# W2 weight streaming in an LSTM-plus-adapter kernel: completion semaphores and load pacing on the sync queue, with the matching waits on the tensor engine

A Trainium2 kernel in raw Bass, reviewed for correctness before it was run.

## The reference

~~~python
import numpy as np
import jax
import jax.numpy as jnp
def _softmax(x, axis=-1):
    return jax.nn.softmax(x, axis=axis)
def _gelu(x):
    return jax.nn.gelu(x, approximate=True)
def _silu(x):
    return jax.nn.silu(x)
def _sigmoid(x):
    return jax.nn.sigmoid(x)
def _layernorm(x, axis=-1, eps=1e-05):
    m = jnp.mean(x, axis=axis, keepdims=True)
    v = jnp.var(x, axis=axis, keepdims=True)
    return (x - m) / jnp.sqrt(v + eps)
def _scatter_add(tgt, idx, src, axis=0):
    return tgt.at[idx].add(src)
def _segment_sum(src, seg, n):
    return jax.ops.segment_sum(src, seg, n)
kernel_name = 'mk_cond_resid_d2_seqx_r4_f5b6bb'
def setup_inputs(seed: int=0):
    np.random.seed(seed)
    _w = jnp.asarray
    def _rec_inputs():
        import jax
        import jax.numpy as jnp
        _rk = jax.random.key(seed)
        x = -0.000125 + 0.9999 * jax.random.normal(jax.random.fold_in(_rk, 1), (16, 256, 256), jnp.float32)
        _lenS = 256 - jax.random.randint(jax.random.fold_in(_rk, 7), (16,), 0, max(1, 256 // 4) + 1, jnp.int32)
        _lenS2 = 256 - jax.random.randint(jax.random.fold_in(_rk, 8), (16,), 0, max(1, 256 // 4) + 1, jnp.int32)
        cond_1024 = -0.00493535 + 1.00056 * jax.random.normal(jax.random.fold_in(_rk, 11), (16, 256), jnp.float32)
        return (x, cond_1024)
    x, cond_1024 = _rec_inputs()
    def _L0_cond_setup():
        import jax, jax.numpy as jnp
        import numpy as np
        import math
        D = 256
        H = 256
        key = jax.random.key(seed)
        k1, k2, k3, k4 = jax.random.split(key, 4)
        x = jax.random.normal(k1, (64, 128, D), dtype=jnp.float32)
        h0 = jax.random.normal(k2, (64, H), dtype=jnp.float32)
        Wx = jax.random.normal(k3, (D, 4 * H), dtype=jnp.float32) / math.sqrt(D)
        Wh = jax.random.normal(k4, (H, 4 * H), dtype=jnp.float32) / math.sqrt(H)
        b = jnp.zeros((4 * H,), dtype=jnp.float32)
        return {'x': x, 'h0': h0, 'Wx': Wx, 'Wh': Wh, 'b': b}
    _L0_cond_all = _L0_cond_setup()
    _L0_cond_in = {k: v for k, v in _L0_cond_all.items() if k in ('Wx', 'Wh', 'b')}
    del _L0_cond_all
    def _L1_cond_setup():
        import jax, jax.numpy as jnp
        import numpy as np
        RANK = 8
        LN_EPS = 1e-05
        key = jax.random.key(seed)
        ks = jax.random.split(key, 8)
        B, T, D = (16, 256, 256)
        A = 256
        I = 256
        OUT = D * RANK * 4
        s = 0.02
        return {'x': jax.random.normal(ks[0], (B, T, D), jnp.float32), 'ada_emb': jax.random.normal(ks[1], (B, A), jnp.float32), 'base_up': jax.random.normal(ks[2], (D, D), jnp.float32) * s, 'base_down': jax.random.normal(ks[3], (D, D), jnp.float32) * s, 'ln_gamma': jnp.ones((A,), jnp.float32), 'ln_beta': jnp.zeros((A,), jnp.float32), 'W1': jax.random.normal(ks[4], (A, I), jnp.float32) / np.sqrt(A), 'bias1': jnp.zeros((I,), jnp.float32), 'W2': jax.random.normal(ks[5], (I, OUT), jnp.float32) / np.sqrt(I), 'bias2': jnp.zeros((OUT,), jnp.float32)}
    _L1_cond_all = _L1_cond_setup()
    _L1_cond_in = {k: v for k, v in _L1_cond_all.items() if k in ('base_up', 'base_down', 'ln_gamma', 'ln_beta', 'W1', 'bias1', 'W2', 'bias2')}
    del _L1_cond_all
    return {'x': x, 'cond_1024': cond_1024, 'L0_cond_Wx': _L0_cond_in['Wx'], 'L0_cond_Wh': _L0_cond_in['Wh'], 'L0_cond_b': _L0_cond_in['b'], 'L1_cond_base_up': _L1_cond_in['base_up'], 'L1_cond_base_down': _L1_cond_in['base_down'], 'L1_cond_ln_gamma': _L1_cond_in['ln_gamma'], 'L1_cond_ln_beta': _L1_cond_in['ln_beta'], 'L1_cond_W1': _L1_cond_in['W1'], 'L1_cond_bias1': _L1_cond_in['bias1'], 'L1_cond_W2': _L1_cond_in['W2'], 'L1_cond_bias2': _L1_cond_in['bias2']}
def reference(x, cond_1024, L0_cond_Wx, L0_cond_Wh, L0_cond_b, L1_cond_base_up, L1_cond_base_down, L1_cond_ln_gamma, L1_cond_ln_beta, L1_cond_W1, L1_cond_bias1, L1_cond_W2, L1_cond_bias2):
    import jax
    import jax.numpy as jnp
    def _L0_cond_ref(x, h0, Wx, Wh, b):
        import jax, jax.numpy as jnp
        import numpy as np
        import math
        D = 256
        H = 256
        xz = jnp.einsum('ntd,dk->ntk', x, Wx) + b
        c0 = jnp.zeros_like(h0)
        def step(carry, xz_t):
            prev_h, prev_c = carry
            z = xz_t + prev_h @ Wh
            ai, af, ao, ag = jnp.split(z, 4, axis=1)
            i = jax.nn.sigmoid(ai)
            f = jax.nn.sigmoid(af)
            o = jax.nn.sigmoid(ao)
            g = jnp.tanh(ag)
            next_c = f * prev_c + i * g
            next_h = o * jnp.tanh(next_c)
            return ((next_h, next_c), next_h)
        _, hs = jax.lax.scan(step, (h0, c0), jnp.swapaxes(xz, 0, 1))
        return jnp.swapaxes(hs, 0, 1)
    def _L1_cond_ref(x, ada_emb, base_up, base_down, ln_gamma, ln_beta, W1, bias1, W2, bias2):
        import jax, jax.numpy as jnp
        import numpy as np
        RANK = 8
        LN_EPS = 1e-05
        B, T, D = x.shape
        R = RANK
        mu = jnp.mean(ada_emb, axis=-1, keepdims=True)
        var = jnp.mean(jnp.square(ada_emb - mu), axis=-1, keepdims=True)
        c = (ada_emb - mu) / jnp.sqrt(var + LN_EPS) * ln_gamma + ln_beta
        h = jax.nn.gelu(c @ W1 + bias1, approximate=False)
        w = h @ W2 + bias2
        a1, b1, a2, b2 = [t.reshape(B, D, R) for t in jnp.split(w, 4, axis=-1)]
        u = jnp.einsum('btd,bdr->btr', x, a2)
        mid = jnp.einsum('btd,dl->btl', x, base_down) + jnp.einsum('btr,blr->btl', u, b2)
        mid = jax.nn.gelu(mid, approximate=False)
        v = jnp.einsum('blr,btl->btr', b1, mid)
        out = jnp.einsum('btl,kl->btk', mid, base_up) + jnp.einsum('bkr,btr->btk', a1, v)
        return x + out
    x = x + _L0_cond_ref(x, cond_1024, L0_cond_Wx, L0_cond_Wh, L0_cond_b)
    x = x + _L1_cond_ref(x, cond_1024, L1_cond_base_up, L1_cond_base_down, L1_cond_ln_gamma, L1_cond_ln_beta, L1_cond_W1, L1_cond_bias1, L1_cond_W2, L1_cond_bias2)
    return x
_drawn_inputs = setup_inputs
def setup_inputs(seed=0):
    import zlib
    import numpy as np
    out = dict(_drawn_inputs(seed))
    spreads = {'L0_cond_b': (0.0, 0.1),
     'L1_cond_ln_gamma': (1.0, 0.2),
     'L1_cond_ln_beta': (0.0, 0.1),
     'L1_cond_bias1': (0.0, 0.1),
     'L1_cond_bias2': (0.0, 0.1)}
    factors = {'L1_cond_base_up': 4.036, 'L1_cond_base_down': 3.93}
    for name, (base, spread) in spreads.items():
        noise = np.random.default_rng([zlib.crc32(name.encode()), seed]).standard_normal(out[name].shape)
        drawn = base * np.exp(spread * noise) if base else spread * noise
        out[name] = jnp.asarray(drawn.astype(out[name].dtype))
    for name, factor in factors.items():
        out[name] = (out[name] * factor).astype(out[name].dtype)
    return out
~~~

## The kernel before

This version failed with a semaphore race:

~~~text
SemaphoreRace: SP (I-94) waits for semaphore $125 w2_loaded2_0 >= 16, which can be met by SP (I-91) (incremented it to 16) and also by SP (I-92) (incremented it to 32): on hardware the wait may pass after either.
~~~

Parts that the change does not touch are left out, as marked.

~~~python
from contextlib import ExitStack
import concourse.bass as bass
from concourse import mybir
F32 = mybir.dt.float32
ALU = mybir.AluOpType
ACT = mybir.ActivationFunctionType
AX = mybir.AxisListType
B, T, D, H = 16, 256, 256, 256
G = 4
P = 128
NQ, NM, C = 4, 2, 32
TB = 8
NBLK = T // TB
RANK = 8
GC = 3 * C
OC = NM * C
ZW = NM * GC + OC
OG = NM
XQ = NQ
XW = G * H // XQ
LN_EPS = 1e-5
QUARTERS = (2, 1, 3, 0)
W_FIRST = 9
W_COLS = D * RANK // NQ
W_HALF = W_COLS // 2
EARLY = 2
W_PLACED = 16 * NQ
N_PIECES = 8
PIECES = ((0, 0, 0, 2, 2, 4, 5, 7, 8), (0, 1, 2, 3, 4, 5, 6, 7, 8), (0, 1, 2, 3, 4, 5, 6, 7, 8))
EVACUATE_AT = (1, 3, 5, 7)
N_X = 4
WARM_UP = 6
def lstm_adapter(nc, x, cond, Wx, Wh, b, base_up, base_down, gamma, beta, W1, bias1, W2, bias2, out):
    ctx = ExitStack()
    with ctx:
        def sb(name, shape):
            return ctx.enter_context(nc.sbuf_tensor(name, shape, F32))
        def psum(name):
            return ctx.enter_context(nc.psum_tensor(name, [P, 512], F32))
        def sem(name):
            return ctx.enter_context(nc.semaphore(name))
        ident = sb("ident", [P, P])
        zeros = sb("zeros", [P, P])
        rows_of = {n: sb(f"row_{n}", [P, P]) for n in (2, 4)}
        gelu_0 = sb("gelu_0", [1, 1])
        own_row = sb("own_row", [P, B])
        neg_half = sb("neg_half", [B, 1])
        b_pad = sb("b_pad", [P, G * H])
        wx = sb("wx", [P, NM, G * H])
        wh = sb("wh", [P, NM, G * H])
        b_all = sb("b_all", [P, G * H])
        down = sb("down", [P, NM, D])
        up_raw = sb("up_raw", [P, NM, D])
        up_t = sb("up_t", [P, 2, D])
        a1_t = sb("a1_t", [P, D])
        b2_t = sb("b2_t", [P, D])
        b1_w = sb("b1_w", [P, 2, P])
        a2_w = sb("a2_w", [P, NM, P])
        c_in = sb("c_in", [B, D])
        c_gamma = sb("c_gamma", [B, D])
        c_beta = sb("c_beta", [B, D])
        c_mid = sb("c_mid", [B, D])
        c_sq = sb("c_sq", [B, D])
        c_norm = sb("c_norm", [B, D])
        c_stat = sb("c_stat", [B, 5])
        c_t = sb("c_t", [P, 2, B])
        w1 = sb("w1", [P, 2, D])
        b1_col = sb("b1_col", [P, 2])
        hid = sb("hid", [P, 2, B])
        w2_tiles = [sb(f"w2_{n}", [P, 2, D * RANK]) for n in range(3)]
        w2 = {q: w2_tiles[n % 3] for n, q in enumerate(QUARTERS)}
        bias_pad = sb("bias_pad", [P, 4, W_COLS])
        row_of_quadrant = sb("row_of_quadrant", [P, NQ, B])
        w_bias = sb("w_bias", [P, 4, W_COLS])
        w_nat = [sb(f"w_nat{i}", [P, RANK, W_COLS // RANK]) for i in range(2)]
        w_tmp = sb("w_tmp", [P, 2, D])
        x_nat = [sb(f"x_nat{i}", [P, D]) for i in range(2)]
        x_t = [sb(f"x_t{i}", [P, NM, P]) for i in range(N_X)]
        proj = [sb(f"proj{i}", [P, G * H]) for i in range(2)]
        seed = [sb(f"seed{i}", [P, TB, ZW]) for i in range(2)]
        h_first = sb("h_first", [P, NM, B])
        gates_both = [sb(f"gates{i}", [P, NM, 4 * B]) for i in range(2)]
        gates = [[g[:, m, :] for m in range(NM)] for g in gates_both]
        gate_o = sb("gate_o", [P, NM * B])
        prod_both = sb("prod", [P, NM, 2 * B])
        prod = [prod_both[:, m, :] for m in range(NM)]
        h_t = [sb(f"h_t{i}", [P, NM, TB, 32]) for i in range(2)]
        xp = [sb(f"xp{i}", [P, NM, P]) for i in range(2)]
        xp_early = [sb(f"xp_early{i}", [P, NM, P]) for i in range(EARLY)]
        lanes = range(2)
        u_own = [sb(f"u_own{i}", [P, P]) for i in lanes]
        v_own = [sb(f"v_own{i}", [P, P]) for i in lanes]
        act_t = [sb(f"act_t{i}", [P, 2, P]) for i in lanes]
        y_t = sb("y_t", [P, NM, P])
        y_nat = [[sb(f"y_nat{lane}_{i}", [P, D]) for i in range(2)] for lane in lanes]
        z_bank = [psum(f"z{m}") for m in range(NM)]
        o_bank = psum("z_o")
        aux = psum("aux")
        out_bank = psum("out_bank")
        x_bank = [psum(f"x_bank{i}") for i in range(2)]
        tanc_bank = psum("tanc")
        tanc = [tanc_bank[:, 0:B], o_bank[:, 2 * OC:2 * OC + B]]
        cell = [tanc_bank[:, B:2 * B], z_bank[1][:, 2 * GC:2 * GC + B]]
        zt = [z_bank[m][:, GC:2 * GC] for m in range(NM)]
        zt_o = o_bank[:, OC:2 * OC]
        mid_bank, up_bank = (aux, x_bank[0]), (out_bank, x_bank[1])
        consts_made = sem("consts_made")
        b_zeroed, rows_zeroed, rows_made = sem("b_zeroed"), sem("rows_zeroed"), sem("rows_made")
        zeroed = sem("zeroed")
        w_loaded = {n: sem(f"{n}_loaded") for n in
                    ("wx_g", "wx_if", "wx_o", "wh_g", "wh_if", "wh_o", "b", "down", "up", "ln", "cond", "w1")}
        w2_loaded = [[sem(f"w2_loaded{q}_{i}") for i in range(NQ)] for q in range(4)]
        bias_zeroed, bias_loaded, bias_rows_made = sem("bias_zeroed"), sem("bias_loaded"), sem("bias_rows_made")
        bias_psum, bias_ready = sem("bias_psum"), sem("bias_ready")
        w_placed = [sem(f"w_placed{q}") for q in range(4)]
        wx_ready, wh_ready = sem("wx_ready"), sem("wh_ready")
        b_psum = sem("b_psum")
        b_ready = sem("b_ready")
        bits_set = sem("bits_set")
        seeds_zeroed = sem("seeds_zeroed")
        h0_psum = sem("h0_psum")
        ln_step, ln_pow = sem("ln_step"), sem("ln_pow")
        cond_t_psum, cond_t_ready = sem("cond_t_psum"), sem("cond_t_ready")
        hidden_psum, hidden_ready = sem("hidden_psum"), sem("hidden_ready")
        up_psum, up_ready = sem("up_psum"), sem("up_ready")
        w_psum, w_biased = sem("w_psum"), sem("w_biased")
        wt_psum, wt_ready = sem("wt_psum"), sem("wt_ready")
        x_loaded = [sem(f"x_loaded{i}") for i in range(2)]
        xt_psum, xt_ready = sem("xt_psum"), sem("xt_ready")
        xz_psum, xz_ready = sem("xz_psum"), sem("xz_ready")
        seed_loaded = [sem(f"seed_loaded{i}") for i in range(2)]
        both = range(NM)
        seeded = [sem(f"seeded{m}") for m in both]
        seeded_o, zo_ready = sem("seeded_o"), sem("zo_ready")
        z_ready = [sem(f"z_ready{m}") for m in both]
        gates_ready = [sem(f"gates_ready{m}") for m in both]
        prod_ready = [sem(f"prod_ready{m}") for m in both]
        cell_ready = [sem(f"cell_ready{m}") for m in both]
        tanc_ready = [sem(f"tanc_ready{m}") for m in both]
        turned = [sem(f"turned{m}") for m in both]
        turned_o = sem("turned_o")
        ht_ready = [sem(f"ht_ready{m}") for m in both]
        xp_ready = sem("xp_ready")
        u_psum, u_ready = ([sem(f"{n}{i}") for i in lanes] for n in ("u_psum", "u_ready"))
        mid_psum, act_ready = ([sem(f"{n}{i}") for i in lanes] for n in ("mid_psum", "act_ready"))
        v_psum, v_ready = ([sem(f"{n}{i}") for i in lanes] for n in ("v_psum", "v_ready"))
        out_psum, y_ready = ([sem(f"{n}{i}") for i in lanes] for n in ("out_psum", "y_ready"))
        y_psum, y_copied = ([sem(f"{n}{i}") for i in lanes] for n in ("y_psum", "y_copied"))
        stored = [[sem(f"stored{lane}_{i}") for i in range(2)] for lane in lanes]
        block = ctx.enter_context(nc.Block())
        class Blk:
            def __init__(self, it, par, shift=0):
                self.k = it * 2 + par + shift
                self.par, self.turn, self.p = self.k % 2, self.k // 2, par
            def plus(self, n):
                return Blk(0, 0, self.k + n)
            def at_least(self, n):
                return self.k >= n
            def exists(self):
                return 0 <= self.k < NBLK
        def schedule(one_block):
            for pair in range(NBLK // 2):
                for par in range(2):
                    one_block(Blk(pair, par), pair < NBLK // 2 - 1)
        class Job:
            def __init__(self, blk, lane):
                self.blk, self.lane = blk, lane
                self.seq = blk.plus(-EARLY) if lane == 0 else blk
                self.xp = xp[blk.par] if lane == 0 else xp_early[blk.k]
        def follower(k):
            return Job(k.plus(-1), 0) if k.at_least(EARLY + 1) else None
        def early(k):
            n = k.k - (NBLK - 2)
            return Job(Blk(0, 0, n), 1) if 0 <= n < EARLY else None
        def deferred(k):
            return k.plus(-1).k < NBLK - 2
        end = Blk(NBLK // 2, 0)
        last = follower(end)
        @block.sync
        def _(sp):
            def load_x(f):
                first = f.k * TB
                if f.at_least(2):
                    sp.wait_ge(xt_psum, f.k - 1)
                sp.dma_start(x_nat[f.par][:, :], x[:, first:first + TB, :]).then_inc(x_loaded[f.par], 16)
            def load_seed(f):
                consumed = f.k * TB - TB
                if f.at_least(2):
                    for gone in (*seeded, seeded_o):
                        sp.wait_ge(gone, consumed)
                else:
                    sp.wait_ge(seeds_zeroed, f.k + 1)
                for j in range(NQ):
                    sp.wait_ge(xz_ready, f.k * XQ + (j + 1))
                    sp.dma_start(seed[f.par][32 * j:32 * j + B, :, :], proj[f.par][:, ZW * j:ZW * (j + 1)])\
                      .then_inc(seed_loaded[f.par], 16)
            def store_y(a):
                first = a.blk.k * TB
                sp.wait_ge(y_copied[a.lane], a.seq.k + 1)
                sp.dma_start(out[:, first:first + TB, :], y_nat[a.lane][a.seq.par][:, :])\
                  .then_inc(stored[a.lane][a.seq.par], 16)
            by_half = "(m p) n -> p m n"
            def load_cols(dst, src, lo, src_lo, n, name):
                sp.dma_start(dst[:, :, lo:lo + n], src.rearrange(by_half, m=NM)[:, :, src_lo:src_lo + n])\
                  .then_inc(w_loaded[name], 16)
            w2_parts = W2.rearrange("(k p) (q j h n) -> q h k p j n", p=P, q=4, j=NQ, n=W_HALF)
            def load_w2(piece):
                n, i = divmod(piece, NQ)
                q, (h, kc) = QUARTERS[n], divmod(i, 2)
                if piece > 0:
                    sp.wait_ge(w2_loaded[QUARTERS[(piece - 1) // NQ]][(piece - 1) % NQ], 16)
                if piece == 3 * NQ:
                    sp.wait_ge(w_psum, 2)
                for rows in (slice(0, P // 2), slice(P // 2, P)):
                    sp.dma_start(w2[q][rows, kc, :].rearrange("p (j h n) -> p h j n", j=NQ, n=W_HALF)[:, h],
                                 w2_parts[q, h, kc, rows]).then_inc(w2_loaded[q][i], 16)
            load_x(Blk(0, 0))
            load_cols(wx, Wx, 2 * H, 3 * H, H, "wx_g")
            load_cols(wx, Wx, 0, 0, 2 * H, "wx_if")
            load_cols(wx, Wx, 3 * H, 2 * H, H, "wx_o")
            load_cols(wh, Wh, 2 * H, 3 * H, H, "wh_g")
            load_cols(wh, Wh, 0, 0, 2 * H, "wh_if")
            load_cols(wh, Wh, 3 * H, 2 * H, H, "wh_o")
            load_x(Blk(0, 1))
            sp.dma_start(c_gamma[:, :], gamma.partition_broadcast(B)).then_inc(w_loaded["ln"], 16)
            sp.dma_start(c_beta[:, :], beta.partition_broadcast(B)).then_inc(w_loaded["ln"], 16)
            bias_j = bias2.rearrange("(q j n) -> j q n", q=4, j=NQ)
            sp.wait_ge(bias_zeroed, 1)
            for j in range(NQ):
                sp.dma_start(bias_pad[32 * j:32 * j + 1, :, :], bias_j[j:j + 1]).then_inc(bias_loaded, 16)
            load_seed(Blk(0, 0))
            load_x(Blk(0, 0, 2))
            sp.dma_start(w1[:, :, :], W1.rearrange("(k p) n -> p k n", p=P)).then_inc(w_loaded["w1"], 16)
            sp.dma_start(b1_col[:, :], bias1.rearrange("(k p) -> p k", p=P),
                         allow_slow_non_contiguous=True).then_inc(w_loaded["w1"], 16)
            load_cols(up_raw, base_up, 0, 0, D, "up")
            load_seed(Blk(0, 1))
            load_cols(down, base_down, 0, 0, D, "down")
            def one_block(k, front):
                if not k.at_least(1):
                    load_w2(0)
                    load_w2(1)
                if k.plus(3).exists():
                    load_x(k.plus(3))
                for piece in {0: range(2, 7), 1: range(7, 13), 2: range(13, 4 * NQ)}.get(k.k, ()):
                    load_w2(piece)
                if front:
                    load_seed(k.plus(2))
                done = follower(k.plus(-1))
                if done and done.seq.exists():
                    store_y(done)
                if early(k):
                    store_y(early(k))
            schedule(one_block)
            store_y(follower(Blk(NBLK // 2 - 1, 1)))
            store_y(last)
            for lane, jobs in enumerate((NBLK - EARLY, EARLY)):
                for i in range(2):
                    sp.wait_ge(stored[lane][i], 16 * ((jobs + 1 - i) // 2))
        @block.scalar
        def _(act):
            act.dma_start(c_in[:, :], cond).then_inc(w_loaded["cond"], 16)
            act.wait_ge(b_zeroed, 1)
            act.dma_start(b_pad[0:1, :], b.rearrange("(a n) -> a n", a=1)).then_inc(w_loaded["b"], 16)
            act.wait_ge(zeroed, 1)
            act.activation(gelu_0[:, :], zeros[0:1, 0:1], ACT.Gelu)
            def evacuate_x(f):
                act.wait_ge(xt_psum, f.k + 1)
                if f.at_least(N_X):
                    act.wait_ge(xp_ready, (f.k - N_X + 1) * 2)
                act.activation(x_t[f.k % N_X][:, :, :],
                               aux[:, 0:NM * P].rearrange("p (m t) -> p m t", m=NM), ACT.Copy,
                               scale=2.0).then_inc(xt_ready, 1)
            def seed_bank(buf, s, m):
                act.activation(z_bank[m][:, 0:GC], seed[buf][:, s, P * m:P * m + GC], ACT.Copy)\
                   .then_inc(seeded[m], 1)
            def seed_o(buf, s):
                act.activation(o_bank[:, 0:OC].rearrange("p (m c) -> p m c", c=C),
                               seed[buf][:, s, :].rearrange("p (m q) -> p m q", m=NM)[:, :, GC:P], ACT.Copy)\
                   .then_inc(seeded_o, 1)
            def gelu_mid(a):
                act.wait_ge(mid_psum[a.lane], a.seq.k + 1)
                if a.seq.at_least(1):
                    act.wait_ge(out_psum[a.lane], a.seq.k)
                act.activation(act_t[a.lane][:, :, :],
                               mid_bank[a.lane][:, 0:2 * P].rearrange("p (l t) -> p l t", l=2),
                               ACT.Gelu, scale=0.5).then_inc(act_ready[a.lane], 1)
            def copy_y(a):
                act.wait_ge(y_psum[a.lane], a.seq.k + 1)
                if a.seq.at_least(2):
                    act.wait_ge(stored[a.lane][a.seq.par], a.seq.turn * 16)
                act.activation(y_nat[a.lane][a.seq.par][:, :], up_bank[a.lane][:, 0:D], ACT.Copy).then_inc(y_copied[a.lane], 1)
            def keep_bias(n):
                act.wait_ge(bias_psum, n + 1)
                act.activation(w_bias[:, QUARTERS[n], :], out_bank[:, :], ACT.Copy).then_inc(bias_ready, 1)
            def make_weights(k, s):
                if k == 0 and s == 3:
                    act.wait_ge(w_loaded["w1"], 32)
                    act.wait_ge(hidden_psum, 1)
                    for i in range(2):
                        act.activation(hid[:, i, :], aux[:, i * B:(i + 1) * B], ACT.Gelu,
                                       bias=b1_col[:, i:i + 1]).then_inc(hidden_ready, 1)
                if k == 0 and s in (4, 5):
                    act.wait_ge(up_psum, s - 3)
                    act.activation(up_t[:, s - 4, :], out_bank[:, 0:D], ACT.Copy).then_inc(up_ready, 1)
                if k == 0 and s in (0, 1, 3):
# ... lines 307 to 321 left out
            act.wait_ge(bits_set, 1)
            act.wait_ge(seed_loaded[0], 16 * NQ)
            for m in both:
                seed_bank(0, 0, m)
            seed_o(0, 0)
            def one_block(k, front):
                a, e, done = follower(k), early(k), follower(k.plus(-1))
                for s in range(TB):
# ... lines 330 to 346 left out
                    if more:
                        if s == TB - 1:
                            act.wait_ge(seed_loaded[ahead.par], (ahead.turn + 1) * (16 * NQ))
                        seed_bank(ahead.par, s_next, 0)
                    gates_of(1)
# ... lines 352 to 377 left out
        def _(pe):
# ... lines 379 to 385 left out
            def project(f, pieces):
                for i in pieces:
                    q, kc = i // 2, i % 2
                    if i == 0:
                        pe.wait_ge(xt_ready, f.k + 1)
# ... lines 391 to 394 left out
                    if i == 2 and not f.at_least(1):
                        pe.wait_ge(ht_ready[1], 1)
                    if kc == 0 and (f.at_least(1) or q >= 2):
                        pe.wait_ge(xz_ready, f.k * XQ + (q - 1))
                    ins = pe.matmul(x_bank[q % 2][:, 0:XW].rearrange("p (m g c) -> p m g c", m=NM, c=C),
                                    x_t[f.k % N_X][:, kc, :],
                                    wx[:, kc, :].rearrange("p (g m j c) -> p j m g c", g=G, m=NM, c=C)[:, q],
                                    start=(kc == 0), stop=(kc == 1))
                    if kc == 1:
                        ins.then_inc(xz_psum, 1)
            def down_rank(a):
# ... lines 406 to 413 left out
            def down_full(a, parts):
                for i in parts:
# ... lines 416 to 419 left out
                    if i == 2 and a.blk.k == EARLY:
                        pe.wait_ge(w_placed[3], W_PLACED)
                    cols = slice(l * P, (l + 1) * P)
                    lhs, rhs = ((down[:, part, cols], a.xp[:, part, :]) if part < 2 else
                                (b2_t[:, cols], u_own[a.lane][:, :]))
# ... lines 425 to 433 left out
            def up_full(a, parts):
                for i in parts:
                    m, part = divmod(i, 3)
                    if i == 0:
                        if a.seq.at_least(1):
                            pe.wait_ge(y_copied[a.lane], a.seq.k)
                        pe.wait_ge(up_ready, 2)
                        if a.blk.k == EARLY:
                            pe.wait_ge(w_biased, 4 * NQ // 2)
                        pe.wait_ge(v_ready[a.lane], a.seq.k + 1)
                    if i == 2 and a.blk.k == EARLY:
                        pe.wait_ge(w_placed[0], W_PLACED)
                    cols = slice(m * P, (m + 1) * P)
                    lhs, rhs = ((up_t[:, part, cols], act_t[a.lane][:, part, :]) if part < 2 else
                                (a1_t[:, cols], v_own[a.lane][:, :]))
                    ins = pe.matmul(up_bank[a.lane][:, cols], lhs, rhs, start=(part == 0), stop=(part == 2))
                    if i == 5:
                        ins.then_inc(out_psum[a.lane], 1)
            def up_rows(a, parts, whole=False):
                y = up_bank[a.lane]
                for part in parts:
                    if part == "l0":
                        if a.seq.at_least(1):
                            pe.wait_ge(y_copied[a.lane], a.seq.k)
                        pe.wait_ge(up_ready, 2)
                        pe.wait_ge(act_ready[a.lane], a.seq.k + 1)
                    if part == "v":
                        pe.wait_ge(v_ready[a.lane], a.seq.k + 1)
                    lhs, rhs, lo = {"l0": (act_t[a.lane][:, 0, :], up_t[:, 0, :], 0),
                                    "l1": (act_t[a.lane][:, 1, :], up_t[:, 1, :], 0),
                                    "v": (v_own[a.lane][:, :], a1_t[:, :], 0),
                                    "x0": (a.xp[:, 0, :], ident[:, :], 0),
                                    "x1": (a.xp[:, 1, :], ident[:, :], P)}[part]
                    width = P if part in ("x0", "x1") else D
                    ins = pe.matmul(y[:, lo:lo + width], lhs, rhs, start=(part == "l0"),
                                    stop=(whole and part == parts[-1]), skip_group_check=True)
                    if part == "l1":
                        ins.then_inc(out_psum[a.lane], 1)
                if whole:
                    ins.then_inc(y_psum[a.lane], 1)
            def transpose_y(a, halves):
                if 0 in halves:
                    pe.wait_ge(y_ready[a.lane], a.seq.k + 1)
                for m in halves:
                    ins = pe.transpose(up_bank[a.lane][:, m * P:(m + 1) * P], y_t[:, m, :], ident[:, :])
                if 1 in halves:
                    ins.then_inc(y_psum[a.lane], 1)
            def spread_bias(n):
                if n == 0:
                    pe.wait_ge(b_ready, 1)
                    pe.wait_ge(bias_rows_made, 1)
                    pe.wait_ge(bias_loaded, 16 * NQ)
                else:
                    pe.wait_ge(bias_ready, n)
                for j in range(NQ):
                    ins = pe.matmul(out_bank[32 * j:32 * j + B, :], row_of_quadrant[:, j, :],
                                    bias_pad[:, QUARTERS[n], :], start=True, stop=True)
                ins.then_inc(bias_psum, 1)
            def make_weights(k, s):
                if k == 0 and s in (0, 1, 3):
                    spread_bias((1, 2, None, 3)[s])
                if k == 0 and s == 2:
                    pe.wait_ge(ln_step, 7)
                    pe.wait_ge(xt_ready, 3)
                    for i in range(2):
                        ins = pe.transpose(aux[:, i * B:(i + 1) * B], c_norm[:, i * P:(i + 1) * P], ident[0:B, 0:B])
                    ins.then_inc(cond_t_psum, 1)
                if k == 0 and s == 3:
                    pe.wait_ge(w_loaded["w1"], 32)
                    pe.wait_ge(cond_t_ready, 1)
                    for i in range(2):
                        for kc in range(2):
                            ins = pe.matmul(aux[:, i * B:(i + 1) * B], w1[:, kc, i * P:(i + 1) * P], c_t[:, kc, :],
                                            start=(kc == 0), stop=(kc == 1))
                    ins.then_inc(hidden_psum, 1)
                if k == 0 and s in (4, 5):
                    if s == 4:
                        pe.wait_ge(bias_ready, NQ)
                        pe.wait_ge(w_loaded["up"], 16)
                    else:
                        pe.wait_ge(up_ready, 1)
                    for m in both:
                        ins = pe.transpose(out_bank[:, m * P:(m + 1) * P], up_raw[:, m, (s - 4) * P:(s - 3) * P],
                                           ident[:, :])
                    ins.then_inc(up_psum, 1)
                if 0 <= k * TB + s - W_FIRST < 4 * NQ:
                    n, i = divmod(k * TB + s - W_FIRST, NQ)
                    q, (h, kc) = QUARTERS[n], divmod(i, 2)
                    if n == 0 and i == 0:
                        pe.wait_ge(hidden_ready, 2)
                        pe.wait_ge(up_ready, 2)
                    elif kc == 0:
                        pe.wait_ge(w_biased, 2 * n + h)
                    pe.wait_ge(w2_loaded[q][i], 32)
                    for j in range(NQ):
                        first = W_COLS * j + W_HALF * h
                        ins = pe.matmul(out_bank[32 * j:32 * j + B, 0:W_HALF], hid[:, kc, :],
                                        w2[q][:, kc, first:first + W_HALF], start=(kc == 0), stop=(kc == 1))
                    if kc == 1:
                        ins.then_inc(w_psum, 1)
                if k == 2 and s in (1, 5):
                    n = s // 4
                    pe.wait_ge(w_placed[QUARTERS[n]], W_PLACED)
                    if n == 0:
                        pe.wait_ge(xt_ready, k + 3)
                    else:
                        pe.wait_ge(wt_ready, 1)
                    for i in range(2):
                        ins = pe.transpose(aux[:, i * P:(i + 1) * P], w_tmp[:, n, i * P:(i + 1) * P], ident[:, :])
                    ins.then_inc(wt_psum, 1)
            pe.wait_ge(zeroed, 1)
            for i in range(WARM_UP):
                ins = pe.matmul((*z_bank, o_bank)[i % 3][:, 0:GC], zeros[:, :], zeros[:, 0:GC], start=True, stop=True)
            pe.wait_ge(consts_made, 3)
            transpose_x(Blk(0, 0), both)
            pe.wait_ge(w_loaded["cond"], 16)
            for m in both:
                ins = pe.transpose(x_bank[1][:, m * B:(m + 1) * B], c_in[:, m * P:(m + 1) * P], ident[0:B, 0:B])
            ins.then_inc(h0_psum, 1)
            pe.matmul(o_bank[:, 0:GC], zeros[:, :], zeros[:, 0:GC], start=True, stop=True).then_inc(bits_set, 1)
            pe.wait_ge(rows_made, 2)
            pe.wait_ge(w_loaded["b"], 16)
            for i, bank in enumerate((out_bank, tanc_bank)):
                for place, gate in enumerate((0, 1, 3, 2)):
                    quarters = bank[:, :].rearrange("p (j m g c) -> p g j m c", j=2, m=NM, c=C)
                    ins = pe.matmul(quarters[:, place], rows_of[4 if gate == 3 else 2][:, :],
                                    b_pad[:, gate * H:(gate + 1) * H]
                                    .rearrange("p (m j c) -> p j m c", m=NM, c=C)[:, 2 * i:2 * i + 2],
                                    start=(place == 0), stop=True, skip_group_check=True)
                ins.then_inc(b_psum, 1)
            project(Blk(0, 0), range(N_PIECES))
            spread_bias(0)
            transpose_x(Blk(0, 1), both)
            project(Blk(0, 1), range(N_PIECES))
            pe.wait_ge(w_loaded["wh_if"], 16)
            pe.wait_ge(w_loaded["wh_o"], 16)
            pe.wait_ge(wh_ready, 1)
            def one_block(k, front):
                a, e, done, f = follower(k), early(k), follower(k.plus(-1)), k.plus(2)
                x_steps = (5, 6) if a else (7, 7)
                pieces = PIECES[2 if a else 1 if k.at_least(1) else 0]
                for s in range(TB):
                    n = k.k * TB + (s + 1)
                    if s > 0:
                        h_prev = h_t[k.par][:, :, s - 1, 0:B]
                    elif k.at_least(1):
                        h_prev = h_t[1 - k.par][:, :, TB - 1, 0:B]
                    else:
                        h_prev = h_first[:, :, 0:B]
                    order = ((0, 0), (1, 0), (0, 1), (1, 1), (0, OG), (1, OG))
                    for i, (kc, m) in enumerate(order):
                        if kc not in [other[0] for other in order[:i]]:
                            pe.wait_ge(ht_ready[kc], n)
                        if kc == 0:
                            pe.wait_ge(seeded_o if m == OG else seeded[m], n)
                        gates_of = wh[:, kc, :].rearrange("p (g u) -> p g u", g=G)
                        for j in range(NQ):
                            rows = slice(32 * j, 32 * j + B)
                            if m == OG:
                                dst = o_bank[rows, 0:OC].rearrange("p (m c) -> p m c", m=NM)
                                rhs = gates_of[:, G - 1, :].rearrange("p (m u) -> p m u", m=NM)[:, :, C * j:C * (j + 1)]
                            else:
                                unit = m * P + C * j
                                dst = z_bank[m][rows, 0:GC].rearrange("p (g c) -> p g c", c=C)
                                rhs = gates_of[:, 0:G - 1, unit:unit + C]
                            ins = pe.matmul(dst, h_prev[:, kc, :], rhs, start=False, stop=(kc == 1),
                                            skip_group_check=True)
                        if kc == 1:
                            ins.then_inc(zo_ready if m == OG else z_ready[m], 1)
                    if done and done.seq.exists():
                        if deferred(k) and s in (3, 4):
                            transpose_y(done, (s - 3,))
                    if s in x_steps and k.plus(3).exists():
                        if not k.at_least(1):
                            pe.wait_ge(hidden_ready, 2)
                        if k.k == 2:
                            pe.wait_ge(wt_ready, 2)
                        if a and s == x_steps[0]:
                            pe.wait_ge(v_ready[0], a.seq.k + 1)
                        transpose_x(k.plus(3), [m for m in both if x_steps[m] == s])
                    if a:
                        if s == 0:
                            if front:
                                pe.wait_ge(xt_ready, f.k + 1)
# ... lines 618 to 650 left out
            for part in range(3):
                for l in range(2):
                    cols = slice(l * P, (l + 1) * P)
                    if part == 2 and l == 0:
                        pe.wait_ge(u_ready[0], last.seq.k + 1)
# ... lines 656 to 675 left out
        def _(dve):
            def evacuate_projection(f, q):
                dve.wait_ge(xz_psum, f.k * XQ + (q + 1))
                if q == 0 and f.at_least(2):
                    dve.wait_ge(seed_loaded[f.par], f.turn * (16 * NQ))
                dve.tensor_tensor(proj[f.par][:, q * XW:(q + 1) * XW], x_bank[q % 2][:, 0:XW],
                                  b_all[:, q * XW:(q + 1) * XW], ALU.add).then_inc(xz_ready, 1)
# ... lines 683 to 711 left out
            dve.tensor_copy(row_of_quadrant[:, :, :], ident[:, :].rearrange("p (j c) -> p j c", c=C)[:, :, 0:1]
                            .to_broadcast([P, NQ, B])).then_inc(bias_rows_made, 1)
            for i, bank in enumerate((out_bank, tanc_bank)):
                dve.wait_ge(b_psum, i + 1)
                dve.tensor_copy(b_all[:, i * 2 * H:(i + 1) * 2 * H], bank[:, :]).then_inc(b_ready, 1)
# ... lines 717 to 757 left out
            def make_weights(k, s):
# ... lines 759 to 770 left out
                u, between = divmod(k * TB + s - W_FIRST - 1, 2)
                if 0 <= u < 2 * NQ and not between:
                    n, h = divmod(u, 2)
                    dve.wait_ge(w_psum, u + 1)
                    if u == 0:
                        dve.wait_ge(bias_ready, NQ)
                    if h == 0 and n >= 2:
                        dve.wait_ge(w_placed[QUARTERS[n - 2]], W_PLACED)
                    pairs = "p (d r) -> p d r"
                    dst = w_nat[n % 2][:, :, W_HALF // RANK * h:W_HALF // RANK * (h + 1)]
                    dve.tensor_tensor(dst.rearrange("p r d -> p d r"),
                                      out_bank[:, 0:W_HALF].rearrange(pairs, r=RANK),
                                      w_bias[:, QUARTERS[n], W_HALF * h:W_HALF * (h + 1)].rearrange(pairs, r=RANK),
                                      ALU.add).then_inc(w_biased, 1)
            def h_free(k):
# ... lines 786 to 824 left out
        def _(pool):
# ... lines 826 to 848 left out
            def place_w(n):
                q, dd = QUARTERS[n], W_COLS // RANK
                pool.wait_ge(w_biased, 2 * n + 2)
                for j in range(NQ):
                    pool.dma_start(places[q][:, dd * j:dd * (j + 1)],
                                   w_nat[n % 2][32 * j:32 * j + B, :, :])\
# ... lines 855 to 860 left out
_INS = ["x", "cond_1024", "L0_cond_Wx", "L0_cond_Wh", "L0_cond_b", "L1_cond_base_up", "L1_cond_base_down",
        "L1_cond_ln_gamma", "L1_cond_ln_beta", "L1_cond_W1", "L1_cond_bias1", "L1_cond_W2", "L1_cond_bias2"]
def kernel(**inputs):
# ... lines 864 to 869 left out
    for name in _INS:
        a = _np.ascontiguousarray(inputs[name])
        arrays[f"in_{name}"] = a
        args.append(nc.dram_tensor(f"in_{name}", a.shape, _mybir.dt.from_np(a.dtype), kind="ExternalInput").ap())
    args.append(nc.dram_tensor("out_0", (B, T, D), F32, kind="ExternalOutput").ap())
# ... lines 875 to 878 left out
~~~

## The change

W2 is streamed to SBUF in sixteen pieces, each loaded as two DMAs of 64 partitions. The change gives every half-piece its own completion semaphore, so that each semaphore counts exactly one DMA. The sync engine paces itself by making each half wait for the same half of the previous piece, which keeps about one piece in flight. The tensor engine waits for both halves of a piece before it multiplies with it.

~~~diff
--- before.py
+++ after.py
@@ -108,9 +108,9 @@
         b_zeroed, rows_zeroed, rows_made = sem("b_zeroed"), sem("rows_zeroed"), sem("rows_made")
         zeroed = sem("zeroed")
         w_loaded = {n: sem(f"{n}_loaded") for n in
                     ("wx_g", "wx_if", "wx_o", "wh_g", "wh_if", "wh_o", "b", "down", "up", "ln", "cond", "w1")}
-        w2_loaded = [[sem(f"w2_loaded{q}_{i}") for i in range(NQ)] for q in range(4)]
+        w2_loaded = [[[sem(f"w2_loaded{q}_{i}_{r}") for r in range(2)] for i in range(NQ)] for q in range(4)]
         bias_zeroed, bias_loaded, bias_rows_made = sem("bias_zeroed"), sem("bias_loaded"), sem("bias_rows_made")
         bias_psum, bias_ready = sem("bias_psum"), sem("bias_ready")
         w_placed = [sem(f"w_placed{q}") for q in range(4)]
         wx_ready, wh_ready = sem("wx_ready"), sem("wh_ready")
@@ -206,15 +206,15 @@
             w2_parts = W2.rearrange("(k p) (q j h n) -> q h k p j n", p=P, q=4, j=NQ, n=W_HALF)
             def load_w2(piece):
                 n, i = divmod(piece, NQ)
                 q, (h, kc) = QUARTERS[n], divmod(i, 2)
-                if piece > 0:
-                    sp.wait_ge(w2_loaded[QUARTERS[(piece - 1) // NQ]][(piece - 1) % NQ], 16)
                 if piece == 3 * NQ:
                     sp.wait_ge(w_psum, 2)
-                for rows in (slice(0, P // 2), slice(P // 2, P)):
+                for r, rows in enumerate((slice(0, P // 2), slice(P // 2, P))):
+                    if piece > 0:
+                        sp.wait_ge(w2_loaded[QUARTERS[(piece - 1) // NQ]][(piece - 1) % NQ][r], 16)
                     sp.dma_start(w2[q][rows, kc, :].rearrange("p (j h n) -> p h j n", j=NQ, n=W_HALF)[:, h],
-                                 w2_parts[q, h, kc, rows]).then_inc(w2_loaded[q][i], 16)
+                                 w2_parts[q, h, kc, rows]).then_inc(w2_loaded[q][i][r], 16)
             load_x(Blk(0, 0))
             load_cols(wx, Wx, 2 * H, 3 * H, H, "wx_g")
             load_cols(wx, Wx, 0, 0, 2 * H, "wx_if")
             load_cols(wx, Wx, 3 * H, 2 * H, H, "wx_o")
@@ -523,9 +523,10 @@
                         pe.wait_ge(hidden_ready, 2)
                         pe.wait_ge(up_ready, 2)
                     elif kc == 0:
                         pe.wait_ge(w_biased, 2 * n + h)
-                    pe.wait_ge(w2_loaded[q][i], 32)
+                    for half in w2_loaded[q][i]:
+                        pe.wait_ge(half, 16)
                     for j in range(NQ):
                         first = W_COLS * j + W_HALF * h
                         ins = pe.matmul(out_bank[32 * j:32 * j + B, 0:W_HALF], hid[:, kc, :],
                                         w2[q][:, kc, first:first + W_HALF], start=(kc == 0), stop=(kc == 1))
~~~

## The check

The check is the build for the chip, then a run in the instruction-level simulator with its race detector on. The run must end, and the outputs must be finite and agree with the reference within bounds. The ways it can end:

A. it passes
B. a data race: two accesses to the same memory (SBUF, PSUM or DRAM) that nothing orders, a PSUM bank conflict among them
C. a semaphore race: a wait that different increments can meet, or an increment or clear that is not ordered with a wait and can change what the wait sees
D. deadlock or hang: instructions wait on each other for ever, whether the build finds the cycle, the simulator stops, or the run times out
E. NaN or inf turns up in an output or on the way
F. wrong values: finite, but they differ from the reference by more than the check allows
G. a read of memory that was never written or still holds another tile's data, or an access out of bounds
H. the build refuses the kernel: no space, an operand or instruction that the hardware rules do not allow, or a check of the builder such as low-precision accumulation
I. the chip stops the program with an error

## The review, before the run

**The new semaphores.** `w2_loaded` is now 4 × 4 × 2 = 32 semaphores. `load_w2` runs once for each piece 0 to 15: 0 and 1, then `range(2, 7)`, `range(7, 13)` and `range(13, 4 * NQ)`. Each `w2_loaded[q][i][r]` therefore receives one `.then_inc(..., 16)` in the whole run.

Every wait on one of them is for 16, on SP and on PE alike. No second increment exists that could meet the wait, so the reported ambiguity (16 or 32 on a shared semaphore) is gone. The Trainium skill's "DMA: Bandwidth & Descriptors" says two in-flight DMAs sharing a semaphore can satisfy a partial wait early. Only the full 16 from one DMA counts as landed, and that is what is now tested.

**Indices.** For piece 4, SP waits on `QUARTERS[3 // 4]` = quarter 2, i = 3, half r. That is the piece issued just before. The final piece has no SP successor, but PE waits for both its halves, so no increment is left unobserved.

**PE reads of w2.** `for half in w2_loaded[q][i]: pe.wait_ge(half, 16)` covers both partition ranges before the four matmuls read `w2[q][:, kc, ...]` over all 128 partitions. The two DMAs write disjoint rows. Other pieces of the tile differ in `h` columns or `kc`.

**Reuse of tile 0.** `w2_tiles[n % 3]` gives quarter 0 (n = 3) the tile of quarter 2 (n = 0). Piece 12 waits `sp.wait_ge(w_psum, 2)`. PE raises `w_psum` at each kc = 1, so 2 means pieces 0 to 3 are consumed. Before that PE had waited for all eight half-loads, so both the write-after-read and the write-after-write are ordered. Pieces 13 to 15 follow on the same SP stream. Moving this wait ahead of the pacing wait changes nothing.

**Deadlock.** Piece 12 is issued in SP block 1. PE consumes piece i at step 9 + i, so `w_psum` reaches 2 at step 12 (k = 1, s = 4). By then SP has issued pieces 0 to 11, `load_x(4)` and `load_seed(2)`, which is what PE needs to get there.

`load_seed(3)` then waits for `seeded` ≥ 16 and `xz_ready` up to 16, all work of blocks 0 and 1. Pieces 13 to 15 are wanted at steps 22 to 24, so PE may stall but no cycle closes. The pacing waits depend only on DMAs already issued.

**Semaphore budget.** The creation list comes to 113 before and 129 after. The old error names the 26th created semaphore as $125. If numbers ascend consecutively, the first is 100 and the last moves from 212 to about 228, below 256. This is an inference about the allocator.

**Other shared DMA semaphores.**
- `bias_loaded` has four DMAs and its visible wait is for 64. `w1` has two DMAs and its visible waits are for 32.
- `seed_loaded` receives 64 per turn. The next turn's first DMA follows `seeded` and `xz_ready`, which come after the ACT and DVE waits on the earlier total.
- `stored` has one DMA per turn. The next store follows `y_copied`, which comes after ACT's wait.
- The final totals are 15 × 16 for each lane 0 buffer and 16 for each lane 1 buffer, matching 30 and 2 jobs.

**PSUM and numerics.** `out_bank` is reused per half-quarter behind `w_biased >= 2 * n + h`, which is untouched. No AP, dtype, accumulation flag or arithmetic changes, and the half-tile DMA shapes already built. No memory is added.

**Least trust.** The earlier run stopped at the first wait of piece 1, so everything after it is unexercised in this version. Some ACT, PE, DVE and Pool code is not shown. A leftover use of the two-level `w2_loaded[q][i]` there would fail at build, but only SP and PE have a reason to touch it. The `ln` wait also lies in hidden code. Nothing visible supports a remaining fault.

Chances: A 82%, B 4%, C 5%, D 3%, E 1%, F 2%, G 1%, H 2%, I 0%.

Forecast: A.

## The result

The version passed the check. It also gave the right result on a Trainium2 chip.

## Why

The version before failed on one wait. The tool named SP (I-94), waiting for `w2_loaded2_0 >= 16`, and two SP increments that could meet it, to 16 and to 32. These were the two half-row DMAs of piece 0, both raising `w2_loaded[q][i]`. The wait was piece 1's pacing wait. After the change the same check passes and a chip run gives the right result.

**One increment per semaphore.** `load_w2` runs once for each of the 16 pieces. Its inner loop issues two DMAs, now with `.then_inc(w2_loaded[q][i][r], 16)`. That makes 32 DMAs on 32 semaphores, and every shown wait on them is for 16. Only one increment can meet each wait, which removes the reported ambiguity.

Sharing a semaphore was not the fault in itself. `w_loaded["w1"]` still takes two DMAs and is awaited at 32, and `bias_loaded` takes four and is awaited at `16 * NQ`. Both passed in this run. The fault was waiting for a part of a shared total while both DMAs that add to it could be in flight.

**The reader.** PE now runs `for half in w2_loaded[q][i]: pe.wait_ge(half, 16)` before matmuls that read all 128 partitions of `w2[q][:, kc, ...]`. Waiting for the first half only could leave the other 64 partitions unordered against their DMA. Keeping the old value 32 would leave PE waiting for a count that none of these semaphores reaches. Neither slip was run.

**The pacing wait.** From piece 1 on, each half waits for the same half of the preceding piece: `sp.wait_ge(w2_loaded[QUARTERS[(piece - 1) // NQ]][(piece - 1) % NQ][r], 16)`. That DMA stands earlier on the same SP stream, so the wait can always be met. An index naming the current piece would make SP wait for a DMA that it had not yet issued (not run).

**Reuse of the tile.** `w2_tiles[n % 3]` gives n = 3 the tile of n = 0. Piece 12 first runs `sp.wait_ge(w_psum, 2)`. PE raises `w_psum` at each kc = 1, so 2 means that pieces 0 to 3 have been multiplied. Before those matmuls PE had waited for both halves of each piece. Old writes and old reads are therefore over before piece 12 is issued. Without this wait, piece 12 could overwrite columns that piece 0's matmuls still need (not run).

**No cycle.** On SP, pieces 0 to 11 stand before piece 12 in code order. PE uses piece i at step 9 + i, so the second `w_psum` comes at step 12 and of W2 needs only pieces 0 to 3. SP waits for PE there, while PE, to reach step 12, needs by the shown waits nothing that stands after piece 12 on SP. The change also put this wait ahead of the pacing wait. It and the pacing wait for half 0 must both pass before piece 12's first DMA.

**Semaphore count.** The list grows from 113 to 129. The build accepted it. The exact numbering is an inference from `$125`.

**What is not settled.** In the shown code the old ambiguous wait guarded no data. PE waited for the full 32, and `w_psum` guarded the tile. Whether the earlier version would have given wrong numbers on a chip is therefore open, because no chip run of it is shown. Whether pacing is needed at all, and whether one semaphore awaited at 32 would have served as well, was not run either.

## On a chip

A simulator pass leaves open the real order in which a DMA's engines finish: the Trainium skill's "DMA: Bandwidth & Descriptors" says that only the full 16 shows that all data has landed, which is what each shown wait on `w2_loaded` now asks of one DMA. The chip result shown was right, but nothing shown says how many runs or which timings it covered.

## The review in hindsight

The forecast was right. The deciding step was the count: "Each `w2_loaded[q][i][r]` therefore receives one `.then_inc(..., 16)` in the whole run," together with the remark that every wait is for 16. Applying the same test to `bias_loaded`, `w1`, `seed_loaded` and `stored` mattered too, because the earlier run had stopped at its first fault and cleared nothing after it.

One sentence is loose. The deadlock paragraph says that SP has issued "pieces 0 to 11, `load_x(4)` and `load_seed(2)`, which is what PE needs to get there". By the shown waits, step 12 needs pieces 0 to 3, and block 1's projection of block 3 needs `load_x(3)`. Block 4's transpose comes at s = 7 of block 1, since `x_steps` is `(7, 7)` there, and block 2's seeds are first needed when step 16 is seeded. The conclusion stands, since what is needed lies before piece 12 in SP's order as well.

## What to carry to other kernels

When one transfer is split into several DMAs on one semaphore, look again at every wait on that semaphore: the waits for a full total passed here, while a wait for a part of it can be met by more than one increment when the DMAs are in flight together. Check too whether a later DMA on the same semaphore can be in flight before a wait for the total has passed. If a wait needs one part only, give each part its own semaphore, then change every waiter to match, both the value and the number of waits. A wait that only paces loads is checked like one that guards data. After a first fault is fixed, count the other shared semaphores as well, since the failing run says nothing about code beyond its stop.
